# A change to a kernel

A Trainium2 kernel in raw Bass. Each change is traced through the code before it is run; then its result is given, and at the end why.

## The inputs

From the reference program:

~~~python
kernel_name = 'mk_conv_attn_hybrid_d4_conv_nhwc256_r4_23a715'
~~~

The reference program's inputs, by name, type and shape:

~~~text
x: float32 [4, 16, 16, 64]
L0_conv_wq: float32 [64, 8]
L0_conv_bq: float32 [8]
L0_conv_wk: float32 [64, 8]
L0_conv_bk: float32 [8]
L0_conv_wv: float32 [64, 64]
L0_conv_bv: float32 [64]
L0_conv_wo: float32 [64, 64]
L0_conv_bo: float32 [64]
L1_conv_wq: float32 [64, 64]
L1_conv_bq: float32 [64]
L1_conv_wk: float32 [64, 64]
L1_conv_bk: float32 [64]
L1_conv_wv: float32 [64, 64]
L1_conv_bv: float32 [64]
L1_conv_rpb: float32 [8, 13, 13]
L2_ffn_Wr: float32 [64, 8]
L2_ffn_br: float32 [8]
L2_ffn_W1: float32 [8, 64, 128]
L2_ffn_b1: float32 [8, 128]
L2_ffn_W2: float32 [8, 128, 64]
L2_ffn_b2: float32 [8, 64]
L2_ffn_gamma: float32 [64]
L2_ffn_beta: float32 [64]
L3_attn_att_w: float32 [192]
L3_attn_z_w: float32 [64, 128]
L3_attn_z_b: float32 [64]
L3_attn_r_w: float32 [64, 128]
L3_attn_r_b: float32 [64]
L3_attn_f_w: float32 [64, 128]
L3_attn_f_b: float32 [64]
L3_ffn_gate_w: float32 [64, 8]
L3_ffn_gate_b: float32 [8]
L3_ffn_w1: float32 [8, 64, 256]
L3_ffn_b1: float32 [8, 256]
L3_ffn_w2: float32 [8, 256, 64]
L3_ffn_b2: float32 [8, 64]
~~~

## The kernel

This version passes the check below. Parts that the changes do not touch are left out, as marked.

~~~python
from contextlib import ExitStack
import numpy as np
import concourse.bass as bass
from concourse import mybir
P = 128
B, HW, C = 4, 16, 64
N = HW * HW
TB = N // P
T = B * TB
C1 = C + 1
D0 = C // 8
# ... lines 12 to 22 stand in the diff
QUAD = 4
LAG = 3
PE_HEADS = (1, 4, 7)
E2, F2, TOPK = 8, 128, 2
CAP2 = float(-(-B * N * 5 // (4 * E2)))
E3, F3 = 8, 256
CAP3 = -(-B * N * 5 // (4 * E3))
SLOTS = E3 * CAP3
PAIRS = E3 // 2
TILES = SLOTS // P
GROUPS = ((0, 2), (2, 3), (3, 5))
# ... lines 34 to 42 left out
def columns(*pairs):
    at, where = 0, {}
    for name, width in pairs:
        where[name] = slice(at, at + width)
# ... lines 47 to 56 stand in the diff
        def sb(name, shape, dt=F32):
            return ctx.enter_context(nc.sbuf_tensor(name, shape, dt))
        sems = {}
        def sem(name):
            if name not in sems:
# ... lines 62 to 76 stand in the diff
            at = taken.get(id(mem), 0)
            size = int(np.prod(shape[1:]))
            taken[id(mem)] = at + size
            v = mem[0:shape[0], at:at + size]
            if len(shape) == 3:
                return v.rearrange("p (a b) -> p a b", a=shape[1])
            return v.rearrange("p (a b c) -> p a b c", a=shape[1], b=shape[2]) if len(shape) == 4 else v
        def view16(mem, *shape):
            at = taken.get(id(mem), 0)
            size = int(np.prod(shape[1:])) // 2
            taken[id(mem)] = at + size
            v = mem[0:shape[0], at:at + size].bitcast(BF16)
            if len(shape) == 3:
                return v.rearrange("p (a b) -> p a b", a=shape[1])
            return v.rearrange("p (a b c) -> p a b c", a=shape[1], b=shape[2]) if len(shape) == 4 else v
        biasQb = view16(half_mem, P, NH, TB * SPAN)
# ... lines 93 to 95 left out
        bias_rest = bias_mem[:, 0:pb].rearrange("p (h s) -> p h s", h=len(PE_HEADS))
        bias_part = bias_mem[:, pb:pb * 5 // 2].bitcast(BF16).rearrange("p (i h s) -> p i h s", i=3, h=len(PE_HEADS))
        mhalf = sb("mhalf", [P, T])
        ident = Cs[:, CST["ident"]]
# ... lines 100 to 109 left out
        X1 = sb("X1", [P, T, C])
        gn_st = sb("gn_st", [C, B, 6])
        gn_e = sb("gn_e", [C1, B, 2])
        gn_g = sb("gn_g", [C, 3 * B])
        gn_sq = sb("gn_sq", [C, B])
        gn_v = sb("gn_v", [C, B])
# ... lines 116 to 126 stand in the diff
        U1 = view(mid_mem, P, 3, TB * SPAN)
        P1 = view(mid_mem, P, 2 * QUAD, TB * SPAN)
        CT1 = view(mid_mem, P, 2, 512)
# ... lines 130 to 134 left out
        LN_STEPS = [("a", TB * b, TB) for b in range(B)] + \
# ... lines 136 to 143 left out
        XN = {s: sb("XN" + s, [P, T, C1]) for s in "abc"}
        XF = {s: sb("XF" + s, [C1, B * N]) for s in "ab"}
# ... lines 146 to 154 left out
        WAs = sb("WAs", [C1, WA_W])
        W2A = view(half_mem, P, E2, C)
        msum = sb("msum", [C, B])
        mean2 = sb("mean2", [C1, B])
# ... lines 159 to 162 left out
        loads1 = sb("loads1", [B, B])
        ones4 = sb("ones4", [B, P])
# ... lines 165 to 192 left out
        prefixb = sb("prefixb", [P, P], BF16)
# ... lines 194 to 207 left out
        twice = sb("twice", [P, C], F32R)
# ... lines 209 to 212 left out
        y3 = view(mid_mem, P, T, C)
        sat3 = view(mid_mem, P, T, C)
        top3 = view(mid_mem, P, T, C)
# ... lines 216 to 223 stand in the diff
                engine.wait_ge(sem("xn_act"), B // 2 * ON_ACT.index((s, half)) + b % (B // 2) + 1)
# ... lines 225 to 248 stand in the diff
                for k in range(2):
                    sp.dma_start(o_t[b + k], Y6[:, TB * (b + k):TB * (b + k) + TB, :]) \
                        .then_inc(sem("out_stored"), 16)
            sp.wait_ge(sem("out_stored"), 16 * B)
        @block.sync
        def _(sp):
            sp.dma_start(XT[:, :], xt).then_inc(sem("xt_landed"), 16)
# ... lines 256 to 270 stand in the diff
            sp.dma_start(W3s[:, :, :], w3).then_inc(sem("w3_landed"), 16)
            sp.dma_start(W2B[:, :, :, :], w2b).then_inc(sem("w2b_landed"), 16)
            final(sp)
        @block.gpsimd
        def _(pool):
            for k, (tile, value) in enumerate([
                    (VX[:, :, C:C1], 1.0), (XN1[C:C1, :], 1.0), (mhalf[:, :], -0.5),
                    (gn_e[C:C1, :, 0], 0.0), (gn_e[C:C1, :, 1], LN_EPS),
                    (V1[:, :, :, HD:VW], 0.0), (V1[:, :, :, HD:HD + 1], 1.0)]):
                if k:
                    pool.wait_ge(sem("pool_const"), k)
# ... lines 282 to 287 stand in the diff
                pool.wait_ge(sem("gn_v"), group + 1)
                pool.tensor_tensor(gn_r[:, columns], gn_v[:, columns], mhalf[0:C, columns], ALU.pow) \
                    .then_inc(sem("gn_rstd"), 1)
                pool.wait_ge(sem("gn_rstd"), group + 1)
                pool.tensor_tensor(gn_nb[:, columns], negated_mean, gn_r[:, columns], ALU.mult).then_inc(sem("gn_nb"), 1)
            group_scale(0, slice(0, 1), gn_g[:, 2:3])
            pool.wait_ge(sem("biasK_landed"), 16)
# ... lines 295 to 318 stand in the diff
                pool.wait_ge(sem("ln_ve"), n + 1)
                pool.tensor_tensor(ln_rs[s][:, t], ln_ve[s][:, t], mhalf[:, t], ALU.pow).then_inc(sem("ln_rs"), 1)
                if (s, half) in ON_ACT:
                    pool.wait_ge(sem("ln_rs"), n + 1)
                    pool.wait_ge(sem("ln_nm"), ON_ACT.index((s, half)) + 1)
                    pool.tensor_tensor(ln_nb[s][:, t], ln_nm[s][:, t], ln_rs[s][:, t], ALU.mult) \
                        .then_inc(sem("ln_nb"), 1)
            for b in range(B):
                for h in range(NH):
                    pool.wait_ge(sem("nm1"), b * NH + h + 1)
                    if b >= 2:
                        pool.wait_ge(sem("s1"), (b - 2) * NH + h + 1)
                    pool.tensor_tensor(
                        diag1[:, b % 2, h, :].rearrange("p (q k) -> p q k", q=TB),
# ... lines 333 to 338 stand in the diff
                rstd("a", b)
            pool.wait_ge(sem("x2_done"), B)
            pool.iota(iota_f[:, :], [[1, SLOTS]], base=1, channel_multiplier=0,
                      allow_small_or_imprecise_dtypes=True).then_inc(sem("later_const"), 1)
# ... lines 343 to 354 left out
            pool.tensor_tensor(SD[:, :, :], ident.unsqueeze(1).to_broadcast([P, T, P]),
                               sid[:, :].unsqueeze(2).to_broadcast([P, T, P]), ALU.mult).then_inc(sem("sd"), 1)
            for h in range(2):
# ... lines 358 to 362 left out
                pool.tensor_tensor(Y6[:, t, :], y3[:, t, :], X5[:, t, :], ALU.add).then_inc(sem("sum3"), 1)
        @block.tensor
        def _(pe):
            def keep_warm(n, idle):
                for _ in range(n):
                    pe.matmul(idle[:, :].rearrange("p (k q) -> p k q", k=4), onesb[:, :],
                              onesb[:, :].unsqueeze(1).to_broadcast([P, 4, P]), start=True, stop=True)
            pe.wait_ge(sem("onesb"), 1)
# ... lines 371 to 375 left out
            pe.wait_ge(sem("w0_landed"), 16)
# ... lines 377 to 395 left out
            pe.wait_ge(sem("scaled"), 1)
# ... lines 397 to 419 left out
            def attend0(b):
                pe.wait_ge(sem("pt0"), b + 1)
                if b == 0:
                    pe.wait_ge(sem("pool_const"), 1)
                    pe.wait_ge(sem("vx"), 1)
                if b < 2:
                    pe.wait_ge(sem("g0"), b + 3)
                else:
                    pe.wait_ge(sem("x1"), b - 1)
                for q in range(TB):
                    for k in range(TB):
                        last = pe.matmul(bank[2 + b % 2][:, q * C1:q * C1 + C1], S_PT[:, b, k, q * P:q * P + P],
                                         VX[:, TB * b + k, :], start=(k == 0), stop=(k == TB - 1))
                last.then_inc(sem("o0"), 1)
# ... lines 434 to 462 stand in the diff
            scores0(1)
            attend0(0)
            scores0(2)
            turn_x1(0)
            turn_p0(1)
            scores0(3)
            pair(0, 0, 1)
            turn_p0(2)
            attend0(1)
            attend0(2)
# ... lines 473 to 537 stand in the diff
                for k in range(TB):
                    for g in range(QUAD):
                        h = QUAD * half + g
# ... lines 541 to 545 left out
            def turn1(b):
# ... lines 547 to 549 left out
                for q in range(TB):
                    for g in range(2):
                        j = q * 2 + g
# ... lines 553 to 566 stand in the diff
                if m >= NH and m % NH == 2:
                    turn1(m // NH - 1)
# ... lines 569 to 573 left out
            def self_attention_c(lhs, hand_on, warm, middle):
                for i in range(B + 5):
                    keep_warm(warm.get(i, 0), bank[7])
                    if 0 <= i - 2 < B:
# ... lines 578 to 581 left out
                        scores(b, lhs, XF["c"]).then_inc(sem("att_s"), 1)
# ... lines 583 to 594 left out
                    if 0 <= i - 4 < B:
# ... lines 596 to 599 left out
                        attend(b, XN["c"], C1).then_inc(sem("att_ct_p"), 1)
                    if i >= 5:
                        hand_on(i - 5)
            def attend_a(b):
                pe.wait_ge(sem("a_exp"), b + 1)
                if b == 0:
                    pe.wait_ge(sem("later_const"), 1)
# ... lines 607 to 627 left out
                        pe.wait_ge(sem("later_const"), 3)
# ... lines 629 to 637 left out
            pe.wait_ge(sem("mean2"), 1)
            pe.wait_ge(sem("wa_landed"), 16)
# ... lines 640 to 688 left out
            def hand_on_c(b):
# ... lines 690 to 694 left out
                for q in range(TB):
                    c = slice(b * N + q * P, b * N + q * P + P)
                    dst = bank[b % 2][:, q * 3 * C:(q + 1) * 3 * C]
# ... lines 698 to 720 left out
            pe.wait_ge(sem("later_const"), 8)
# ... lines 722 to 738 left out
                    pe.wait_ge(sem("onesb"), 2)
# ... lines 740 to 744 left out
            def turn_y(group):
                first, end = GROUPS[group]
                if group == 0:
                    pe.wait_ge(sem("sb"), 2)
# ... lines 749 to 753 left out
            def scatter(group):
                first, end = GROUPS[group]
                pe.wait_ge(sem("yl"), group + 1)
# ... lines 757 to 764 left out
            for q in range(PAIRS + 1):
# ... lines 766 to 780 left out
                if q >= 1:
# ... lines 782 to 790 left out
                    for k in range(2):
                        for r in range(2):
                            last = pe.matmul(bank[f % 2][r * C:r * C + C, 0:CAP3], W2B[:, 2 * f + r, k, :],
                                             H3[:, (2 * f + r) % 4, k, :], start=(k == 0), stop=(k == 1),
                                             skip_group_check=True)
# ... lines 796 to 810 left out
        def _(act):
            act.dma_start(W8[:, :], w8).then_inc(sem("w8_landed"), 16)
            act.dma_start(W0s[:, :], w0).then_inc(sem("w0_landed"), 16)
# ... lines 814 to 822 stand in the diff
            def exp0(b):
                act.wait_ge(sem("nm0"), b + 1)
# ... lines 825 to 828 left out
            def turned_p0(b):
                act.wait_ge(sem("pt0_p"), b + 1)
                act.activation(S_PT[:, b, :, :].rearrange("p k q -> p (k q)"), bank[6 + b % 2][:, :], ACT.Copy) \
# ... lines 832 to 843 stand in the diff
                .then_inc(sem("vx"), 1)
            turned_p0(0)
            exp0(1)
            exp0(2)
            turned_p0(1)
# ... lines 849 to 870 stand in the diff
                    else:
                        act.wait_ge(sem("u1"), by_dve(n) + 1)
                        act.activation(P1[:, n % (2 * QUAD), :], U1[:, n % 3, :], ACT.Exp).then_inc(sem("p1"), 1)
                m = n - LAG - 1
                if m >= 0 and m % NH == NH - 1:
                    b = m // NH
                    act.wait_ge(sem("av1"), (b + 1) * NH // QUAD)
                    if b >= 2:
                        act.wait_ge(sem("turn1"), b - 1)
                    act.activation(CT1[:, b % 2, :], bank[4 + b % 2][:, :], ACT.Copy).then_inc(sem("ct1"), 1)
            def apply_act(s, src, half):
                act.wait_ge(sem("ln_nb"), ON_ACT.index((s, half)) + 1)
# ... lines 883 to 919 left out
            for i in range(B + 1):
# ... lines 921 to 924 left out
                if i >= 1:
                    b = i - 1
                    act.wait_ge(sem("a_s"), b + 1)
                    act.activation(S_PT[:, b, :, :].rearrange("p k q -> p (k q)"), bank[4 + b % 2][:, :], ACT.Exp,
                                   scale=float(C) ** -0.5).then_inc(sem("a_exp"), 1)
# ... lines 930 to 943 left out
            act.wait_ge(sem("pool_const"), 3)
# ... lines 945 to 974 left out
                act.activation(SB[:, h * 512:h * 512 + 512], bank[6 + h][:, :], ACT.Copy).then_inc(sem("sb"), 1)
# ... lines 976 to 978 left out
            def y_high(group):
                first, end = GROUPS[group]
# ... lines 981 to 984 left out
            for q in range(PAIRS + 1):
                for e in range(2 * q, min(2 * q + 2, E3)):
# ... lines 987 to 989 left out
                    act.activation(H3[:, e % 4, 0, :], UP3[0][e % 2][:, 0:CAP3], ACT.Relu,
                                   bias=Cs[:, CST["fb1"]][:, 2 * e:2 * e + 1]).then_inc(sem("h3"), 1)
                if q == PAIRS - 1:
                    y_high(0)
                if q >= 1:
                    f = q - 1
                    act.wait_ge(sem("down3"), f + 1)
                    act.activation(YT[:, f * CAP3:f * CAP3 + CAP3], bank[f % 2][:, 0:CAP3], ACT.Identity,
                                   bias=Cs[:, CST["fb2"]][:, f:f + 1]).then_inc(sem("yt"), 1)
# ... lines 999 to 1009 left out
            for h in range(2):
# ... lines 1011 to 1015 left out
                act.activation(wild3[:, t, :], y3[:, t, :], ACT.Abs, scale=0.0).then_inc(sem("wild3"), 1)
        @block.vector
        def _(dve):
            steps = [0]
            def counted(ins):
                steps[0] += 1
                ins.then_inc(sem("vector_step"), 1)
                return steps[0]
            def then(ins):
                dve.wait_ge(sem("vector_step"), counted(ins))
            dve.memset(onesb[:, :], 1.0).then_inc(sem("onesb"), 1)
            dve.wait_ge(sem("onesb"), 1)
            dve.tensor_copy(onesf[:, :], onesb[:, :]).then_inc(sem("onesb"), 1)
# ... lines 1029 to 1034 left out
            def update0(b):
                v = bank[2 + b % 2][:, 0:TB * C1].rearrange("p (q c) -> p q c", q=TB)
                dve.wait_ge(sem("o0"), b + 1)
                then(dve.reciprocal(rden[:, TB * b:TB * b + TB], v[:, :, C]))
                if b == 0:
                    dve.wait_ge(sem("x_landed"), 16)
                for q in range(TB):
                    t = TB * b + q
                    last = dve.scalar_tensor_tensor(
                        out=X1[:, t, :], in0=v[:, q, 0:C], scalar=rden[:, t:t + 1],
                        in1=X[:, t, :], op0=ALU.mult, op1=ALU.add)
# ... lines 1046 to 1069 stand in the diff
            maximum0(2)
            dve.wait_ge(sem("vector_step"), group_stats(0))
            then(dve.bn_aggr(gn_e[0:C, 0, :], gn_st[:, 0, :]))
            dve.scalar_tensor_tensor(out=gn_e[0:C, 0, 1:2], in0=gn_e[0:C, 0, 0:1], scalar=gn_e[0:C, 0, 0:1],
                                     in1=gn_e[0:C, 0, 1:2], op0=ALU.mult, op1=ALU.add).then_inc(sem("gn_e"), 1)
            group_variance(0, 0, 1)
# ... lines 1076 to 1097 stand in the diff
                                  bank[n % 2][:, 0:TB * SPAN].rearrange("p (q k) -> p q k", q=TB),
                                  AX.X, ALU.max, negate=True).then_inc(sem("nm1"), 1)
            def biased(n):
                dve.wait_ge(sem("s1"), n + 1)
# ... lines 1102 to 1111 left out
            def finish1_divide(b):
                v = bank[6][:, :].rearrange("p (j g w) -> p j g w", j=2 * TB, g=4)
                dve.wait_ge(sem("vector_step"), steps[0])
# ... lines 1115 to 1123 left out
            def blocks_of(s, k):
                n = LN_STEPS.index((s, k * T // 2, T // 2) if s != "a" else (s, TB * k, TB))
                first, blocks = LN_STEPS[n][1:]
                return range(first, first + blocks), n + 1
            def moments(s, src, ready, count, k):
                dve.wait_ge(sem(ready), count)
# ... lines 1130 to 1132 left out
            def aggregate(s, k):
                blocks, n = blocks_of(s, k)
                t = slice(blocks[0], blocks[-1] + 1)
                dve.wait_ge(sem("vector_step"), steps[0])
# ... lines 1137 to 1140 left out
                dve.tensor_scalar(ln_ve[s][:, t], ln_mv[s][:, t, 1], LN_EPS, None, ALU.add).then_inc(sem("ln_ve"), 1)
# ... lines 1142 to 1147 left out
            def apply(s, src, k):
                blocks, n = blocks_of(s, k)
                dve.wait_ge(sem("ln_mv"), n)
                dve.wait_ge(sem("ln_rs"), n)
                for t in blocks:
                    last = dve.tensor_scalar(XN[s][:, t, 0:C], src[:, t, :], ln_mv[s][:, t, 0:1], ln_rs[s][:, t:t + 1],
# ... lines 1154 to 1166 stand in the diff
                        finish1_reciprocal(b)
                    if step == 3:
                        finish1_divide(b)
# ... lines 1170 to 1181 left out
            def maxima_c(b):
                dve.wait_ge(sem("att_s"), b + 1)
                t = slice(TB * b, TB * b + TB)
                rows = bank[4 + b % 2][:, :].rearrange("p (q k) -> p q k", q=TB)
                dve.tensor_reduce(nmaxc[:, t], rows, AX.X, ALU.max, negate=True).then_inc(sem("att_nm"), 1)
# ... lines 1187 to 1208 left out
            dve.tensor_scalar(mean2[0:C, :], msum[:, :], 1.0 / N, None, ALU.mult).then_inc(sem("mean2"), 1)
# ... lines 1210 to 1213 left out
            dve.tensor_scalar(lg[:, 1, :], lg[:, 0, :], col[:, 2:3], None, ALU.mult).then_inc(sem("r_rw"), 1)
# ... lines 1215 to 1224 left out
            dve.tensor_scalar(col[:, 6:7], lg[:, 6, 0:1], -1.0, None, ALU.mult).then_inc(sem("r_nm"), 1)
# ... lines 1226 to 1318 left out
            rows = bank[4][:, 0:T * E3].rearrange("p (t e) -> p t e", t=T)
# ... lines 1320 to 1325 left out
            first = Cs[:, CST["first"]].rearrange("p (t e) -> p t e", t=T)
# ... lines 1327 to 1336 left out
            dve.tensor_copy(twice[:, :], Cs[:, CST["twice"]]).then_inc(sem("xl"), 1)
# ... lines 1338 to 1344 left out
            dve.wait_ge(sem("later_const"), 9)
# ... lines 1346 to 1357 left out
            dve.wait_ge(sem("sb"), 2)
# ... lines 1359 to 1364 left out
            def y_low(group):
                first, end = GROUPS[group]
                j = slice(2 * first, 2 * end)
                dve.wait_ge(sem("yh"), group + 1)
                dve.tensor_tensor(YHL[:, j, 1, :], TURN_Y[group][:, 0:(end - first) * P].rearrange("p (j c) -> p j c", c=C),
                                  YHL[:, j, 0, :].bitcast(F32), ALU.subtract).then_inc(sem("yl"), 1)
            for e in range(E3):
# ... lines 1372 to 1374 left out
                dve.tensor_scalar(H3[:, e % 4, 1, :], UP3[1][e % 2][:, 0:CAP3],
                                  Cs[:, CST["fb1"]][:, 2 * e + 1:2 * e + 2], 0.0, ALU.add, ALU.max).then_inc(sem("h3_v"), 1)
# ... lines 1377 to 1407 left out
def pack(pairs, where, rows, width):
    a = np.zeros((rows, width), np.float32)
    for name, value in pairs.items():
        a[:value.shape[0], where[name]] = value
# ... lines 1412 to 1420 stand in the diff
    start = np.array([window_start(i) for i in range(HW)])
    n = np.arange(N)
    i, j = n // HW, n % HW
# ... lines 1424 to 1432 left out
def kernel(**inputs):
# ... lines 1434 to 1437 left out
    pair = np.zeros((C1, C), np.float32)
    for c in range(C):
        pair[c, c // 2 * 2:c // 2 * 2 + 2] = 0.5
    pair[C] = 1.0
    tile, side = np.divmod(np.arange(TILES)[None], 2)
    s = p[:, None] + P * tile
    cst = pack({
# ... lines 1445 to 1448 left out
        "rev": np.tile(np.arange(E3, 0, -1, dtype=np.float32), (P, T)),
        "first": np.tile(np.arange(E3, dtype=np.float32) * CAP3, (P, T)),
        "expert": np.tile(np.arange(E3, dtype=np.float32), (P, T)),
# ... lines 1452 to 1457 stand in the diff
                         with_bias(a["L0_conv_wk"], a["L0_conv_bk"]).T], 1)
    wvT = np.zeros((C1, C1), np.float32)
    wvT[:C] = with_bias(a["L0_conv_wv"], a["L0_conv_bv"]).T
# ... lines 1461 to 1469 stand in the diff
    y3 = np.zeros((C1, C1), np.float32)
    y3[np.arange(C), np.arange(C)] = att[2 * C:]
    y3[C, :C] = att[C:2 * C]
# ... lines 1473 to 1475 left out
    wa = pack({
        "w1": np.concatenate([a["L2_ffn_W1"].transpose(1, 0, 2).reshape(C, E2 * F2),
                              a["L2_ffn_b1"].reshape(1, E2 * F2)]),
        "wr": with_bias(a["L2_ffn_Wr"], a["L2_ffn_br"]),
        "b2": a["L2_ffn_b2"].T,
        "y3": y3,
# ... lines 1482 to 1487 stand in the diff
        "w3": np.tile(a["L3_ffn_w1"].transpose(1, 0, 2), (2, 1, 1)),
        "w2a": a["L2_ffn_W2"].transpose(1, 0, 2),
        "w2b": a["L3_ffn_w2"].reshape(E3, 2, P, C).transpose(2, 0, 1, 3),
# ... lines 1491 to 1500 left out
~~~

## The check

Each version is built for the chip and then run in the instruction-level simulator with its race detector on. The run must end, and the outputs must be finite and agree with the reference within bounds. A version can fail by a data race, a semaphore race, a deadlock, NaN or inf, wrong values, a read of memory that it has not written, or a refusal by the build. The simulator fills memory that was never written with NaN and refuses most reads of bytes that still belong to an earlier tile. The race detector takes semaphore waits and drains, with what follows from them, as order. Queue order serves between TensorE's matmuls and transposes, except in the row-tile case below; on another engine it does not order a compute instruction's write after an earlier compute instruction's read, whatever the distance. It also counts as data races, when nothing orders them, two engines on one PSUM bank and 32-partition quadrant, reads included; two matmuls from different row tiles of one tiling mode into one bank and quadrant; and two Pool instructions in which different Q7 cores both read or both write the same 16 partitions, the cores being counted from each operand's start partition. A wait on an engine's compute instruction covers its earlier compute instructions. Most reads of SBUF or PSUM bytes last written under another tensor's name are refused, padding included.

## Change 1, to the kernel above

~~~diff
--- before.py
+++ after.py
@@ -12,11 +12,10 @@
 NH, HD, WIN = 8, 8, 7
 SPAN = (P // HW + WIN // 2) * HW
 OFF = (0, N - SPAN)
-NT = 9
-KS = NT * HD
+GROUP = 32
 VW = 32
 MASKED = -1e30
-WARM = {"update": 2, "group": 4, "scale": 6, "start": 9, "weights": 2, "stacks": 8, "b_norm": 12, "logits": 2, "loads": 4, "routing": 10,
+WARM = {"start": 9, "weights": 2, "b_norm": 12, "logits": 2, "loads": 4, "routing": 10,
         "selection": 11, "c_norm": 34, "c_steps": {1: 1, 2: 3, 3: 3}, "a_steps": {3: 4},
         "d_norm": 18, "d_norm_2": 2, "first_expert": 5, "slots": 9}
 AHEAD = 3
@@ -47,10 +46,10 @@
         at += width
     return where, at
 CST, CST_W = columns(("ident", P), ("prefix", P), ("pair", C), ("unpair", C), ("rev", T * E3),
-                     ("first", T * E3), ("slot", 10), ("expert", T * E3), ("fb1", E3 * 2), ("twice", C), ("fb2", PAIRS))
-W0, W0_W = columns(("wvT", C1), ("wo", C), ("wqk1", 2 * C), ("wv1", C))
+                     ("first", T * E3), ("slot", 10), ("expert", T * E3), ("fb1", E3 * 2), ("twice", C), ("fb2", PAIRS), ("half", 2))
+W0, W0_W = columns(("wvT", C1), ("wo", C))
 WA, WA_W = columns(("w1", E2 * F2), ("wr", E2), ("b2", E2), ("y3", C1), ("gx", 3 * C), ("ga", 3 * C),
-                   ("gate", E3))
+                   ("gate", E3), ("wq1", P), ("wk1", P), ("wv1", C))
 def hybrid_kernel(nc, x, xt, w8, w0, wa, w3, w2a, w2b, cst, bias_q, bias_k, lnw, out):
     ctx = ExitStack()
     with ctx:
@@ -62,15 +61,14 @@
                 sems[name] = ctx.enter_context(nc.semaphore(name))
             return sems[name]
         bank = [ctx.enter_context(nc.psum_tensor(f"bank{i}", [P, 512], F32)) for i in range(8)]
-        qk_parts = nc.dram_tensor("qk_parts", (B, 5, 2 * C, N), BF16, kind="Internal").ap()
         W8 = sb("W8", [D0, 2 * C1])
         W0s = sb("W0s", [C1, W0_W])
         Cs = sb("Cs", [P, CST_W])
         identb = sb("identb", [P, P], BF16)
         onesb = sb("onesb", [P, P], BF16)
         bias_mem = sb("bias_mem", [P, 2 * NH * TB * SPAN])
-        mid_mem = sb("mid_mem", [P, 7232 + (2 * QUAD - 3) * TB * SPAN])
-        half_mem = sb("half_mem", [P, 4992])
+        mid_mem = sb("mid_mem", [P, 6208 + (2 * QUAD - 3) * TB * SPAN])
+        half_mem = sb("half_mem", [P, 3456])
         stack_mem = sb("stack_mem", [P, B * NH * N])
         taken = {}
         def view(mem, *shape):
@@ -116,11 +114,8 @@
         gn_r = sb("gn_r", [C, B])
         gn_nb = sb("gn_nb", [C, B])
         XN1 = sb("XN1", [C1, B * N])
-        qkr = view(mid_mem, P, B * N)
-        part = view16(half_mem, P, 3, B * N)
-        words = B * NH * N // 2
-        QS, KSt = [stack_mem[0:KS, k * words:(k + 1) * words].bitcast(BF16)
-                   .rearrange("r (b h n) -> r b h n", b=B, h=NH) for k in range(2)]
+        Q1 = view(stack_mem, P, B, N)
+        K1 = view(stack_mem, P, B, 2, N)
         V1 = view(mid_mem, P, T, NH, VW)
         nm1 = sb("nm1", [P, B, NH, TB], BF16)
         diag1 = view16(half_mem, P, 2, NH, TB * P)
@@ -216,8 +211,10 @@
         wild3 = view(mid_mem, P, T, C)
         Y6 = view(mid_mem, P, T, C)
         table = sb("table", [1, 1])
+        def on_pe(n):
+            return n >= NH and n % NH in PE_HEADS
         def by_dve(n):
-            return n - sum(k % NH in PE_HEADS for k in range(n))
+            return n - sum(on_pe(k) for k in range(n))
         def normed(engine, s, b):
             half = b // (B // 2)
             if (s, half) in ON_ACT:
@@ -225,24 +222,11 @@
             else:
                 others = sum((s, h) in ON_ACT for h in range(half))
                 engine.wait_ge(sem(s + "_xn"), b + 1 - B // 2 * others)
-        QK_BANK = (4, 6, 5, 4)
+        X1T_BANK = (0, 5, 6, 7)
         UP3 = ((bank[3], bank[4]), (bank[5], bank[2]))
         TURN_Y = (bank[6], bank[3], bank[4])
         block = ctx.enter_context(nc.Block())
         o_t = out.rearrange("b (q p) c -> b p q c", p=P)
-        def store_parts(queue, b, parts, at):
-            queue.wait_ge(sem("qk_part"), 2 * b + parts - 1)
-            queue.dma_start(qk_parts[b, at:at + parts].rearrange("i r n -> r i n"), part[:, 0:parts, b * N:b * N + N]) \
-                .then_inc(sem(f"parts_stored{b}"), 16)
-        def load_stack(queue, b, pieces):
-            queue.wait_ge(sem(f"parts_stored{b}"), 2 * 16)
-            for kind, piece in pieces:
-                side, stack = (0, QS) if kind == "queries" else (1, KSt)
-                first = 0 if kind == "queries" else piece
-                stack = stack[3 * HD * piece:3 * HD * piece + 3 * HD]
-                rows = qk_parts[b, first:first + 3].rearrange("i (d s h) n -> s (i d) (h n)", d=HD, s=2)[side]
-                queue.dma_start(stack[:, b, :, :].rearrange("r h n -> r (h n)"), rows) \
-                    .then_inc(sem(f"stack_landed{b}"), 16)
         def final(sp):
             for b in range(0, B, 2):
                 sp.wait_ge(sem("y6"), b + 2)
@@ -256,15 +240,8 @@
             sp.dma_start(Cs[:, :], cst).then_inc(sem("cst_landed"), 16)
             sp.dma_start(X[:, :, :], x.rearrange("b (q p) c -> p (b q) c", p=P)).then_inc(sem("x_landed"), 16)
             sp.dma_start(biasQ[:, :, :], bias_q).then_inc(sem("biasQ_landed"), 16)
+            sp.dma_start(WAs[:, :], wa).then_inc(sem("wa_landed"), 16)
             sp.dma_start(biasK[:, :, :], bias_k).then_inc(sem("biasK_landed"), 16)
-            sp.dma_start(WAs[:, :], wa).then_inc(sem("wa_landed"), 16)
-            store_parts(sp, 0, 2, 3)
-            store_parts(sp, 0, 3, 0)
-            load_stack(sp, 0, [("keys", 1), ("queries", 0), ("queries", 1)])
-            for b in range(1, B):
-                store_parts(sp, b, 2, 3)
-                store_parts(sp, b, 3, 0)
-                load_stack(sp, b, [(kind, piece) for piece in range(3) for kind in ("queries", "keys")])
             sp.wait_ge(sem("x2_done"), B)
             sp.dma_start(W2A[:, :, :], w2a).then_inc(sem("w2a_landed"), 16)
             sp.dma_start(gb[:, :, :], lnw.unsqueeze(0).to_broadcast([P, 2, C])).then_inc(sem("gb_landed"), 16)
@@ -282,6 +259,14 @@
                 pool.memset(tile, value).then_inc(sem("pool_const"), 1)
             pool.wait_ge(sem("cst_landed"), 16)
             pool.tensor_copy(identb[:, :], ident).then_inc(sem("pool_const"), 1)
+            for k, (tile, value) in enumerate([
+                    (XN["a"][:, :, C:C1], 1.0), (XN["c"][:, :, C:C1], 1.0), (XF["a"][C:C1, :], 1.0),
+                    (XF["b"][C:C1, :], 1.0),
+                    (mean2[C:C1, :], 1.0), (ones4[:, :], 1.0), (loads1[:, :], float(N))]):
+                if k:
+                    pool.wait_ge(sem("later_const"), k)
+                pool.memset(tile, value).then_inc(sem("later_const"), 1)
+            pool.tensor_copy(prefixb[:, :], Cs[:, CST["prefix"]]).then_inc(sem("later_const"), 1)
             pool.wait_ge(sem("biasQ_landed"), 16)
             pool.tensor_copy(biasQb[:, :, :], biasQ[:, :, :]).then_inc(sem("pool_const"), 1)
             def group_scale(group, columns, negated_mean):
@@ -295,24 +280,9 @@
             pool.wait_ge(sem("pool_const"), 9)
             some_heads = slice(PE_HEADS[0], NH, PE_HEADS[1] - PE_HEADS[0])
             pool.tensor_copy(bias_part[:, 0, :, :], biasK[:, some_heads, :]).then_inc(sem("bias_part"), 1)
-            pool.wait_ge(sem("qk_part"), 2)
             pool.wait_ge(sem("bias_part"), 1)
             pool.tensor_tensor(bias_rest[:, :, :], biasK[:, some_heads, :], bias_part[:, 0, :, :], ALU.subtract) \
                 .then_inc(sem("bias_part"), 1)
-            group_scale(1, slice(1, B), gn_g[:, 2 * B + 1:3 * B])
-            pool.wait_ge(sem("bias_part"), 2)
-            pool.tensor_copy(bias_part[:, 1, :, :], bias_rest[:, :, :]).then_inc(sem("bias_part"), 1)
-            pool.wait_ge(sem("bias_part"), 3)
-            pool.tensor_tensor(bias_part[:, 2, :, :], bias_rest[:, :, :], bias_part[:, 1, :, :], ALU.subtract) \
-                .then_inc(sem("bias_part"), 1)
-            for k, (tile, value) in enumerate([
-                    (XN["a"][:, :, C:C1], 1.0), (XN["c"][:, :, C:C1], 1.0), (XF["a"][C:C1, :], 1.0),
-                    (XF["b"][C:C1, :], 1.0),
-                    (mean2[C:C1, :], 1.0), (ones4[:, :], 1.0), (loads1[:, :], float(N))]):
-                if k:
-                    pool.wait_ge(sem("later_const"), k)
-                pool.memset(tile, value).then_inc(sem("later_const"), 1)
-            pool.tensor_copy(prefixb[:, :], Cs[:, CST["prefix"]]).then_inc(sem("later_const"), 1)
             def rstd(s, half=0):
                 n = LN_STEPS.index((s, half * T // 2, T // 2) if s != "a" else (s, TB * half, TB))
                 t = slice(LN_STEPS[n][1], LN_STEPS[n][1] + LN_STEPS[n][2])
@@ -333,6 +303,15 @@
                         identb[:, :].unsqueeze(1).to_broadcast([P, TB, P]),
                         nm1[:, b, h, :].unsqueeze(2).to_broadcast([P, TB, P]), ALU.mult) \
                         .then_inc(sem("diag1"), 1)
+                    if b == 0 and h == 3:
+                        group_scale(1, slice(1, B), gn_g[:, 2 * B + 1:3 * B])
+                    if b == 0 and h == 5:
+                        pool.wait_ge(sem("bias_part"), 2)
+                        pool.tensor_copy(bias_part[:, 1, :, :], bias_rest[:, :, :]).then_inc(sem("bias_part"), 1)
+                    if b == 0 and h == 7:
+                        pool.wait_ge(sem("bias_part"), 3)
+                        pool.tensor_tensor(bias_part[:, 2, :, :], bias_rest[:, :, :], bias_part[:, 1, :, :],
+                                           ALU.subtract).then_inc(sem("bias_part"), 1)
                     if h == 6 and b >= 2:
                         rstd("a", b - 2)
             for b in range(2, B):
@@ -434,29 +413,33 @@
             def turn_x1(b):
                 pe.wait_ge(sem("x1"), b + 1)
                 for q in range(TB):
-                    last = pe.transpose(bank[b][0:C, q * P:q * P + P], X1[:, TB * b + q, :], ident)
+                    last = pe.transpose(bank[X1T_BANK[b]][0:C, q * P:q * P + P], X1[:, TB * b + q, :], ident)
                 last.then_inc(sem("x1t_p"), 1)
             def pair(group, first, count):
                 pe.wait_ge(sem("gn_e"), group + 1)
                 if group == 0:
                     pe.wait_ge(sem("pool_const"), 5)
                 at = N + 3 * first
-                pe.matmul(bank[0][0:C, at:at + 2 * count], Cs[0:C1, CST["pair"]],
+                dst = bank[X1T_BANK[group * (B - 1)]]
+                pe.matmul(dst[0:C, at:at + 2 * count], Cs[0:C1, CST["pair"]],
                           gn_e[:, first:first + count, :].rearrange("c b k -> c (b k)"), start=True, stop=True)
-                pe.matmul(bank[0][0:C, at + 2 * count:at + 3 * count], Cs[0:C, CST["unpair"]],
+                pe.matmul(dst[0:C, at + 2 * count:at + 3 * count], Cs[0:C, CST["unpair"]],
                           gn_e[0:C, first:first + count, 0], start=True, stop=True).then_inc(sem("gn_pair"), 1)
             def project(b):
-                if b == 2:
-                    pe.wait_ge(sem("xn1_v"), 1)
-                else:
-                    pe.wait_ge(sem("xn1"), min(b, 2) + 1)
+                pe.wait_ge(sem("xn1"), b + 1)
                 if b == 0:
                     pe.wait_ge(sem("pool_const"), 7)
-                    pe.wait_ge(sem("scaled"), 2)
-                if b == 3:
-                    pe.wait_ge(sem("qk_rest"), 1)
-                pe.matmul(bank[QK_BANK[b]][:, 0:N], W0s[:, W0["wqk1"]], XN1[:, b * N:b * N + N],
-                          start=True, stop=True).then_inc(sem("qk_p"), 1)
+                    pe.wait_ge(sem("wa_landed"), 16)
+                k_bank, q_bank, at = (6, 4, 0) if b == 0 else (X1T_BANK[b], X1T_BANK[b], N)
+                pe.matmul(bank[k_bank][:, 0:N], WAs[:, WA["wk1"]], XN1[:, b * N:b * N + N],
+                          start=True, stop=True).then_inc(sem("k1_p"), 1)
+                pe.matmul(bank[q_bank][:, at:at + N], WAs[:, WA["wq1"]], XN1[:, b * N:b * N + N],
+                          start=True, stop=True).then_inc(sem("q1_p"), 1)
+            def values1(first, end, to):
+                for t in range(first, end):
+                    last = pe.matmul(to[:, t * C:t * C + C], XN1[:, t * P:t * P + P], WAs[:, WA["wv1"]],
+                                     start=True, stop=True)
+                last.then_inc(sem("v1_p"), 1)
             scores0(0)
             values0()
             turn_p0(0)
@@ -473,65 +456,86 @@
             project(0)
             turn_p0(3)
             turn_x1(1)
-            turn_x1(2)
-            attend0(3)
-            keep_warm(WARM["update"], bank[7])
-            turn_x1(3)
-            keep_warm(WARM["group"], bank[7])
-            pair(1, 1, 3)
-            keep_warm(WARM["scale"], bank[7])
-            project(1)
-            project(2)
-            project(3)
-            for t in range(T):
-                last = pe.matmul(bank[7][:, t * C:t * C + C], XN1[:, t * P:t * P + P], W0s[:, W0["wv1"]],
-                                 start=True, stop=True)
-            last.then_inc(sem("v1_p"), 1)
-            def max_scores(b, h):
+            pe.wait_ge(sem("x1"), 3)
+            values1(0, TB, bank[2])
+            def head_rows(h):
+                return slice(GROUP * (h % QUAD), GROUP * (h % QUAD) + GROUP)
+            def max_bias(b, h):
                 n = b * NH + h
                 if n == 0:
-                    keep_warm(WARM["stacks"], bank[0])
-                if h == 0:
-                    pe.wait_ge(sem(f"stack_landed{b}"), 6 * 16)
-                    if b == 0:
-                        pe.wait_ge(sem("pool_const"), 9)
+                    pe.wait_ge(sem("pool_const"), 9)
                 if n >= 2:
                     pe.wait_ge(sem("nm1"), n - 1)
                 for q in range(TB):
-                    dst = bank[n % 2][:, q * SPAN:q * SPAN + SPAN]
-                    pe.matmul(dst, QS[:, b, h, q * P:q * P + P], KSt[:, b, h, OFF[q]:OFF[q] + SPAN],
-                              start=True, stop=False)
-                    last = pe.matmul(dst, identb[:, :], biasQb[:, h, q * SPAN:q * SPAN + SPAN],
-                                     start=False, stop=True)
-                last.then_inc(sem("mx1"), 1)
-            def exact_scores(b, h):
+                    pe.matmul(bank[n % 2][:, q * SPAN:q * SPAN + SPAN], identb[:, :],
+                              biasQb[:, h, q * SPAN:q * SPAN + SPAN], start=(q == 0), stop=False, skip_group_check=True)
+            def keys_ready(b, h):
+                if h == 0 and b == 0:
+                    pe.wait_ge(sem("q1"), 1)
+                if h % QUAD == 0:
+                    pe.wait_ge(sem("k1"), 2 * b + h // QUAD + 1)
+                    if b >= 1:
+                        pe.wait_ge(sem("q1"), b + 1)
+            def max_product(b, h, q):
+                n = b * NH + h
+                r = head_rows(h)
+                return pe.matmul(bank[n % 2][:, q * SPAN:q * SPAN + SPAN], Q1[r, b, q * P:q * P + P],
+                                 K1[r, b, h // QUAD, OFF[q]:OFF[q] + SPAN], start=False, stop=(q == TB - 1),
+                                 skip_group_check=True)
+            def exact_biases(b, h):
                 n = b * NH + h
                 pe.wait_ge(sem("diag1"), n + 1)
+                if n == 0:
+                    pe.wait_ge(sem("v1"), 1)
                 if n >= 2:
-                    if (n - 2) % NH in PE_HEADS:
+                    if on_pe(n - 2):
                         pe.wait_ge(sem("p1"), n - 1)
                     else:
                         pe.wait_ge(sem("u1"), by_dve(n - 2) + 1)
-                if n == PE_HEADS[0]:
+                if n == 1:
+                    pe.wait_ge(sem("x1"), B)
+                if n == NH + PE_HEADS[0]:
                     pe.wait_ge(sem("bias_part"), 4)
                 for k in range(TB):
                     span = slice(k * SPAN, k * SPAN + SPAN)
                     dst = bank[2 + n % 2][:, span]
-                    pe.matmul(dst, KSt[:, b, h, k * P:k * P + P], QS[:, b, h, OFF[k]:OFF[k] + SPAN],
-                              start=True, stop=False)
-                    if h in PE_HEADS:
+                    pe.matmul(dst, onesb[:, :], diag1[:, b % 2, h, OFF[k]:OFF[k] + SPAN],
+                              start=(k == 0), stop=False, skip_group_check=True)
+                    if on_pe(n):
                         for i in range(3):
                             pe.matmul(dst, identb[:, :], bias_part[:, i, PE_HEADS.index(h), span],
-                                      start=False, stop=False)
-                    last = pe.matmul(dst, onesb[:, :], diag1[:, b % 2, h, OFF[k]:OFF[k] + SPAN],
-                                     start=False, stop=True)
-                last.then_inc(sem("s1"), 1)
+                                      start=False, stop=False, skip_group_check=True)
+            def exact_product(b, h, k):
+                n = b * NH + h
+                r = head_rows(h)
+                return pe.matmul(bank[2 + n % 2][:, k * SPAN:k * SPAN + SPAN], K1[r, b, h // QUAD, k * P:k * P + P],
+                                 Q1[r, b, OFF[k]:OFF[k] + SPAN], start=False, stop=(k == TB - 1),
+                                 skip_group_check=True)
+            def max_scores(b, h):
+                max_bias(b, h)
+                keys_ready(b, h)
+                for q in range(TB):
+                    last = max_product(b, h, q)
+                last.then_inc(sem("mx1"), 1)
+            def both_scores(n):
+                here = divmod(n, NH)
+                ahead = divmod(n + AHEAD, NH)
+                if n + AHEAD < B * NH:
+                    max_bias(*ahead)
+                    keys_ready(*ahead)
+                exact_biases(*here)
+                for i in range(TB):
+                    if n + AHEAD < B * NH:
+                        mx = max_product(*ahead, i)
+                    ex = exact_product(*here, i)
+                if n + AHEAD < B * NH:
+                    mx.then_inc(sem("mx1"), 1)
+                ex.then_inc(sem("s1"), 1)
             def attend1(quad):
                 b, half = divmod(quad, NH // QUAD)
                 pe.wait_ge(sem("p1"), QUAD * (quad + 1))
-                if quad == 0:
-                    pe.wait_ge(sem("v1"), 1)
-                    pe.wait_ge(sem("qk_rest"), B)
+                if b == 1 and half == 0:
+                    pe.wait_ge(sem("v1"), 2)
                 if half == 0 and b >= 2:
                     pe.wait_ge(sem("ct1"), b - 1)
                 c0 = half * N
@@ -553,14 +557,26 @@
                         last = pe.transpose(bank[6][:, j * P:j * P + P],
                                             CT1[:, b % 2, g * N + q * P:g * N + q * P + P], ident)
                 last.then_inc(sem("turn1"), 1)
-            for n in range(AHEAD):
-                max_scores(n // NH, n % NH)
+            max_scores(0, 0)
+            attend0(3)
+            turn_x1(2)
+            max_scores(0, 1)
+            turn_x1(3)
+            max_scores(0, 2)
             for n in range(B * NH + LAG):
-                b, h = divmod(n, NH)
-                if b < B:
-                    if n + AHEAD < B * NH:
-                        max_scores((n + AHEAD) // NH, (n + AHEAD) % NH)
-                    exact_scores(b, h)
+                if n < B * NH:
+                    both_scores(n)
+                if n == 0:
+                    pair(1, 1, 3)
+                if n == 3:
+                    project(1)
+                if n == 6:
+                    project(2)
+                if n == 8:
+                    project(3)
+                if n == 10:
+                    pe.wait_ge(sem("k1"), 2 * B)
+                    values1(TB, T, bank[7])
                 m = n - LAG
                 if m >= 0 and m % QUAD == QUAD - 1:
                     attend1(m // QUAD)
@@ -814,9 +830,6 @@
             act.wait_ge(sem("a0"), 1)
             act.activation(A0[:, :], bank[6][0:C1, 0:C1], ACT.Copy, scale=float(D0) ** -0.5) \
                 .then_inc(sem("scaled"), 1)
-            act.wait_ge(sem("w0_landed"), 16)
-            wq = W0s[:, W0["wqk1"]].rearrange("c (d s h) -> c d s h", d=HD, s=2)[:, :, 0, :]
-            act.activation(wq, wq, ACT.Copy, scale=float(HD) ** -0.5).then_inc(sem("scaled"), 1)
             for b in range(B):
                 act.wait_ge(sem("g0_p"), b + 1)
                 act.activation(G0[:, b * N:b * N + N], bank[b][0:C1, 0:N], ACT.Copy).then_inc(sem("g0"), 1)
@@ -832,12 +845,22 @@
                     .then_inc(sem("pt0"), 1)
             def normed0(b):
                 act.wait_ge(sem("gn_nb"), min(b, 1) + 1)
-                act.activation(XN1[0:C, b * N:b * N + N], bank[b][0:C, 0:N], ACT.Identity,
+                act.activation(XN1[0:C, b * N:b * N + N], bank[X1T_BANK[b]][0:C, 0:N], ACT.Identity,
                                bias=gn_nb[:, b:b + 1], scale=gn_r[:, b:b + 1]).then_inc(sem("xn1"), 1)
-            def high_part(b):
-                act.wait_ge(sem("qk_p"), b + 1)
-                act.activation(part[:, 0, b * N:b * N + N], bank[QK_BANK[b]][:, 0:N], ACT.Copy) \
-                    .then_inc(sem("part_high"), 1)
+            def keys1(b):
+                act.wait_ge(sem("k1_p" if b == 0 else "q1_p"), b + 1)
+                for s in range(2):
+                    act.activation(K1[:, b, s, :], bank[6 if b == 0 else X1T_BANK[b]][:, 0:N], ACT.Copy,
+                                   scale=Cs[:, CST["half"]][:, s:s + 1]).then_inc(sem("k1"), 1)
+            def queries1(b):
+                act.wait_ge(sem("q1_p"), b + 1)
+                act.activation(Q1[:, b, :], bank[X1T_BANK[b]][:, N:2 * N], ACT.Copy, scale=float(HD) ** -0.5) \
+                    .then_inc(sem("q1"), 1)
+            def values1(first, end, of):
+                act.wait_ge(sem("v1_p"), 1 + (first > 0))
+                act.activation(V1[:, first:end, :, 0:HD],
+                               of[:, first * C:end * C].rearrange("p (t h d) -> p t h d", t=end - first, h=NH),
+                               ACT.Copy).then_inc(sem("v1"), 1)
             exp0(0)
             act.wait_ge(sem("vx_p"), 1)
             act.activation(VX[:, :, 0:C], bank[7][:, :].rearrange("p (t c) -> p t c", t=T), ACT.Copy) \
@@ -849,22 +872,31 @@
             turned_p0(2)
             normed0(0)
             exp0(3)
-            high_part(0)
+            keys1(0)
             turned_p0(3)
-            load_stack(act, 0, [("keys", 0), ("keys", 2), ("queries", 2)])
-            normed0(1)
-            normed0(3)
-            for b in range(1, B):
-                high_part(b)
-            act.wait_ge(sem("v1_p"), 1)
-            act.activation(V1[:, :, :, 0:HD],
-                           bank[7][:, :].rearrange("p (t h d) -> p t h d", t=T, h=NH), ACT.Copy).then_inc(sem("v1"), 1)
+            values1(0, TB, bank[2])
             for n in range(B * NH + LAG + 2):
                 b, h = divmod(n, NH)
                 if b < B:
                     if n >= 2 * QUAD and n % QUAD == 0:
                         act.wait_ge(sem("av1"), n // QUAD - 1)
-                    if h in PE_HEADS:
+                    if n == 2:
+                        normed0(1)
+                    if n == 4:
+                        queries1(1)
+                        keys1(1)
+                        normed0(2)
+                    if n == 6:
+                        normed0(3)
+                    if n == 8:
+                        queries1(2)
+                        keys1(2)
+                    if n == 10:
+                        queries1(3)
+                        keys1(3)
+                    if n == 12:
+                        values1(TB, T, bank[7])
+                    if on_pe(n):
                         act.wait_ge(sem("s1"), n + 1)
                         act.activation(P1[:, n % (2 * QUAD), :], bank[2 + n % 2][:, 0:TB * SPAN], ACT.Exp) \
                             .then_inc(sem("p1"), 1)
@@ -1046,24 +1078,19 @@
                 last.then_inc(sem("x1"), 1)
             def group_stats(b):
                 dve.wait_ge(sem("x1t_p"), b + 1)
-                return counted(dve.bn_stats(gn_st[:, b, :], bank[b][0:C, 0:N]))
+                return counted(dve.bn_stats(gn_st[:, b, :], bank[X1T_BANK[b]][0:C, 0:N]))
             def group_variance(group, first, count):
                 t = slice(first, first + count)
                 at = 3 * first
                 dve.wait_ge(sem("gn_pair"), group + 1)
-                then(dve.tensor_copy(gn_g[:, at:at + 3 * count], bank[0][0:C, N + at:N + at + 3 * count]))
+                then(dve.tensor_copy(gn_g[:, at:at + 3 * count], bank[X1T_BANK[group * (B - 1)]][0:C, N + at:N + at + 3 * count]))
                 means = gn_g[:, at:at + 2 * count].rearrange("c (b k) -> c b k", k=2)
                 then(dve.tensor_tensor(gn_sq[:, t], means[:, :, 0], gn_g[:, at + 2 * count:at + 3 * count], ALU.mult))
                 dve.tensor_tensor(gn_v[:, t], means[:, :, 1], gn_sq[:, t], ALU.add).then_inc(sem("gn_v"), 1)
-            def lower_parts(b):
-                c = slice(b * N, b * N + N)
-                dve.wait_ge(sem("part_high"), b + 1)
-                dve.tensor_tensor(qkr[:, c], bank[QK_BANK[b]][:, 0:N], part[:, 0, c], ALU.subtract) \
-                    .then_inc(sem("qk_rest"), 1)
-                dve.wait_ge(sem("qk_rest"), b + 1)
-                dve.tensor_copy(part[:, 1, c], qkr[:, c]).then_inc(sem("qk_part"), 1)
-                dve.wait_ge(sem("qk_part"), 2 * b + 1)
-                dve.tensor_tensor(part[:, 2, c], qkr[:, c], part[:, 1, c], ALU.subtract).then_inc(sem("qk_part"), 1)
+            def queries1(b):
+                dve.wait_ge(sem("q1_p"), b + 1)
+                dve.tensor_scalar(Q1[:, b, :], bank[4][:, 0:N], float(HD) ** -0.5, None, ALU.mult) \
+                    .then_inc(sem("q1"), 1)
             maximum0(0)
             maximum0(1)
             update0(0)
@@ -1076,22 +1103,8 @@
             maximum0(3)
             update0(1)
             update0(2)
+            queries1(0)
             group_stats(1)
-            lower_parts(0)
-            group_stats(2)
-            update0(3)
-            dve.wait_ge(sem("vector_step"), group_stats(3))
-            for b in range(1, B):
-                last = dve.bn_aggr(gn_e[0:C, b, :], gn_st[:, b, :])
-            then(last)
-            then(dve.tensor_tensor(gn_sq[:, 1:B], gn_e[0:C, 1:B, 0], gn_e[0:C, 1:B, 0], ALU.mult))
-            dve.tensor_tensor(gn_e[0:C, 1:B, 1], gn_e[0:C, 1:B, 1], gn_sq[:, 1:B], ALU.add).then_inc(sem("gn_e"), 1)
-            group_variance(1, 1, B - 1)
-            dve.wait_ge(sem("gn_nb"), 2)
-            dve.tensor_scalar(XN1[0:C, 2 * N:3 * N], bank[2][0:C, 0:N], gn_r[:, 2:3], gn_nb[:, 2:3],
-                              ALU.mult, ALU.add).then_inc(sem("xn1_v"), 1)
-            for b in range(1, B):
-                lower_parts(b)
             def maxima(n):
                 dve.wait_ge(sem("mx1"), n + 1)
                 dve.tensor_reduce(nm1[:, n // NH, n % NH, :],
@@ -1154,13 +1167,24 @@
                                              ALU.subtract, ALU.mult)
                     if t % TB == TB - 1:
                         last.then_inc(sem(s + "_xn"), 1)
-            for n in range(AHEAD):
-                maxima(n)
+            maxima(0)
+            update0(3)
+            group_stats(2)
+            maxima(1)
+            dve.wait_ge(sem("vector_step"), group_stats(3))
+            for b in range(1, B):
+                last = dve.bn_aggr(gn_e[0:C, b, :], gn_st[:, b, :])
+            then(last)
+            then(dve.tensor_tensor(gn_sq[:, 1:B], gn_e[0:C, 1:B, 0], gn_e[0:C, 1:B, 0], ALU.mult))
+            dve.tensor_tensor(gn_e[0:C, 1:B, 1], gn_e[0:C, 1:B, 1], gn_sq[:, 1:B], ALU.add).then_inc(sem("gn_e"), 1)
+            maxima(2)
             for n in range(B * NH + 5):
                 if n + AHEAD < B * NH:
                     maxima(n + AHEAD)
-                if n < B * NH and n % NH not in PE_HEADS:
+                if n < B * NH and not on_pe(n):
                     biased(n)
+                if n == 0:
+                    group_variance(1, 1, B - 1)
                 b, step = (n - 4) // NH - 1, (n - 4) % NH
                 if b >= 0:
                     if step == 2:
@@ -1412,9 +1436,10 @@
     return a
 def with_bias(w, b):
     return np.concatenate([w, b[None, :]], 0)
-def feature_side_head(wq, wk):
-    both = [w.reshape(-1, NH, HD).swapaxes(1, 2) for w in (wq, wk)]
-    return np.stack(both, 2).reshape(-1, 2 * NH * HD)
+def by_row_group(w):
+    groups = np.zeros((w.shape[0], QUAD, GROUP // HD, HD), np.float32)
+    groups[:, :, 0:NH // QUAD, :] = w.reshape(-1, NH // QUAD, QUAD, HD).swapaxes(1, 2)
+    return groups.reshape(-1, P)
 def bias_tables(rpb):
     q = np.full((P, NH, TB, SPAN), MASKED, np.float32)
     k = np.full((P, NH, TB, SPAN), MASKED, np.float32)
@@ -1452,6 +1477,7 @@
         "fb1": a["L3_ffn_b1"].reshape(E3, 2, P).transpose(2, 0, 1).reshape(P, E3 * 2),
         "twice": np.tile(np.eye(C, dtype=np.float32), (2, 1)),
         "fb2": a["L3_ffn_b2"].reshape(PAIRS, 2 * C).T,
+        "half": (p[:, None] % GROUP // HD == np.arange(2)[None]).astype(np.float32),
         "slot": ((s // CAP3 * 2 + side) * CAP3 + s % CAP3 + 1).astype(np.float32),
     }, CST, P, CST_W)
     w8 = np.concatenate([with_bias(a["L0_conv_wq"], a["L0_conv_bq"]).T,
@@ -1461,9 +1487,6 @@
     wvT[C, C] = 1.0
     w0 = pack({
         "wvT": wvT, "wo": with_bias(a["L0_conv_wo"], a["L0_conv_bo"]),
-        "wqk1": feature_side_head(with_bias(a["L1_conv_wq"].T, a["L1_conv_bq"]),
-                                  with_bias(a["L1_conv_wk"].T, a["L1_conv_bk"])),
-        "wv1": with_bias(a["L1_conv_wv"].T, a["L1_conv_bv"]),
     }, W0, C1, W0_W)
     bias_q, bias_k = bias_tables(a["L1_conv_rpb"])
     att = a["L3_attn_att_w"]
@@ -1482,6 +1505,9 @@
         "gx": with_bias(gw[:, :C].T, gbias),
         "ga": gw[:, C:].T,
         "gate": with_bias(a["L3_ffn_gate_w"], a["L3_ffn_gate_b"]),
+        "wq1": by_row_group(with_bias(a["L1_conv_wq"].T, a["L1_conv_bq"])),
+        "wk1": by_row_group(with_bias(a["L1_conv_wk"].T, a["L1_conv_bk"])),
+        "wv1": with_bias(a["L1_conv_wv"].T, a["L1_conv_bv"]),
     }, WA, C1, WA_W)
     arrays = {
         "x": a["x"].reshape(B, N, C), "xt": with_bias(a["x"].reshape(B * N, C).T, np.ones(B * N, np.float32)), "w8": w8, "w0": w0, "wa": wa,
~~~

### Trace

**Step 1. Hunks.**
- Constants: `GROUP = 32`; `W0` loses wqk1/wv1, `WA` gains wq1/wk1/wv1, `CST` gains "half".
- Memory: `mid_mem` −1024 words, `half_mem` −1536, DRAM `qk_parts` gone; `Q1`, `K1` become views of `stack_mem`.
- Helpers: `on_pe`, `by_dve`, `X1T_BANK = (0, 5, 6, 7)`.
- SP: part stores and stack loads gone, `WAs` loaded earlier.
- Pool: later_const memsets earlier; group_scale(1) and bias parts 1, 2 move inside the diag1 loop.
- PE: `turn_x1`, `pair`, `project`, `values1` on new banks; scores split into a bias pass and row-group products; `both_scores`.
- ACT: `keys1`, `queries1`, `values1`, spread over the loop.
- DVE: `queries1(0)`; maxima and group statistics interleaved.
- Host: `by_row_group`, "half".

**Step 2. Space and views.** Phase-1 `half_mem`: biasQb 8·352/2 = 1408 plus diag1 2·8·256/2 = 2048, total 3456, the new size exactly. Removing `part` frees 1536 and removing `qkr` frees 1024 of `mid_mem`, each matching its shrinkage. `Q1` takes 1024 words and `K1` 2048 of 8192 in `stack_mem`. Would a later view overflow now that `taken` advances for stack_mem? `W2A` is a view of `half_mem` after it is full, so some reset of `taken` must stand in the omitted lines; its form is not visible.

**Step 3. Packing.** Head h = 4s+g goes to column 32g+8s+d. `half[p, s]` is 1 where p%32//8 == s, so `K1[:, b, s]` keeps one head per group and zeros the other. The 32-row product at rows 32(h%4) with slot h//4 is q_h·k_h. The scale HD^-0.5 is on Q only, both in DVE `queries1(0)` and ACT `queries1(b)`. Values agree with the old ones up to rounding.

**Step 4. Is accumulation right?** The q=0 bias matmul has `start=True` and clears the bits of the 2 KiB bank over four quadrants. The q=1 bias at columns 176..351 finds clear bits and overwrites. The products then add on set bits. The exact side has the same form: onesb·diag1 for k=0 starts, k=1 overwrites, then parts and products add. No second start occurs before `stop`.

**Step 5. Row tiles.** In trip n the products alternate between group (n+3)%4 in bank (n+3)%2 and group n%4 in bank 2+n%2. At n=0: group 3 into bank 1, group 0 into bank 2. Different row tiles, different banks. The next tile into bank 2 is head 2, whose bias pass waits `u1` ≥ 1, after s1 of head 0. Bank 1's next user, head 5, waits `nm1` ≥ 4. The 128-row bias pass and the 32-row product share a bank, but are not two row tiles of one tiling mode. Starts 0/32/64/96 are the legal ones in the Trainium skill's TensorE page; no tile position is written out, so 96 rests on the builder deriving it.

**Step 6. Early banks.** project(0) writes 6 and 4 after `xn1` ≥ 1; normed0(0) on ACT follows turned_p0(2) (bank 6) and exp0(2) (bank 4). turn_x1(1) writes bank 5 after turn_p0(3), which consumes exp0(3)'s result (its wait is not shown). values1 writes bank 2 after `x1` ≥ 3. max_scores(0,0) writes bank 0 after normed0(0), which follows the gn_g copy.

Can turn_x1(2) overwrite bank 6 while the second keys1(0) reads it? keys_ready waited only `k1` ≥ 1. But attend0(3) waits `pt0` ≥ 4, and turned_p0(3) comes after keys1(0) on ACT, so both reads are covered. turn_x1(3) into bank 7 waits `x1` 4, which follows the same instruction.

**Step 7. Loop banks.** exact_biases(0) waits `v1` 1 before bank 2; n=1 waits `x1` 4 before bank 3. pair(1) puts columns 259..267 in bank 7 after `gn_e` 2, hence after group_stats(3). project(3) overwrites them only after `xn1` 4, which follows gn_nb 2 and the copy. project(1) on bank 5 waits `xn1` 2; ACT reads it at n=4. attend1(2) on bank 5 waits `p1` 12. turn1(0) on bank 6 follows `ct1` 1, later on ACT than queries1/keys1(2). values1(2..7) on bank 7 waits `k1` 8.

**Step 8. Startup deadlock?** DVE queries1(0) needs project(0), which needs normed0(0): available. maxima(0) needs mx1 1, before attend0(3) on PE. update0(3), turn_x1(2), group_stats(2), max_scores(0,1), maxima(1), turn_x1(3), group_stats(3), max_scores(0,2) unwind in that order.

**Step 9. Loop deadlock?** both_scores(0) needs nm1 2 and diag1 1. DVE trip 0: maxima(3), biased(0), then gn_pair 2 from PE after both_scores(0). Pool stops at h=3 for gn_v 2, with diag1 at 4; PE needs diag1 5 only in trip 4. ACT trip 2 gets gn_nb 2; PE project(1) in trip 3 gets `xn1` 2. ACT trip 4 gets q1_p 2; PE trip 5 (head 8 ahead) asks `k1` 3, `q1` 2. PE trip 6 asks `xn1` 3, done in ACT trip 4; trip 8 asks 4, done in ACT trip 6. ACT trip 8 asks av1 1 (PE trip 6). PE trip 10 asks `k1` 8 from ACT trip 10, whose previous exponential needs s1 10. Trip 13 (head 16 ahead) asks k1 5, q1 3, given in ACT trip 8. The last trips, 29..31, add no maxima; LAG trips only attend.

**Step 10. Counts and semaphores.** `bias_part` reaches 4 at Pool h=7; PE asks at n=9, the first `on_pe` head. `by_dve(9)` = 9, `by_dve(10)` = 9, so u1 counts match DVE's skipping. `q1` is raised first by DVE, then by ACT only after project(1), which PE issues after its wait on q1 1: one increment per threshold. `v1`: attend1(2) in trip 14 asks 2; ACT gives it in trip 12. later_const still gives 8, then 9 with the iota.

**Step 11. New reads.** `WAs` is waited in project(0). `Cs["half"]` on ACT: `k1_p` follows PE work using `Cs["pair"]`, so the load is ordered through PE, whose first wait on it is in omitted lines. Pool's moved memsets with start partition 64 stay chained by `later_const` waits. bias_rest overlays biasQ's bytes only if biasQ sits first; either way `pool_const` 9 precedes it. biased(n) for heads 1, 4, 7 of b=0 reads biasK, which Pool only reads. The omitted biased lines cannot be checked for the U1 ring; a `p1`-based wait would hold.

**Step 12. Weighing.** No fault follows from the printed lines. The riskiest new access is turn_x1(2) over keys1(0)'s bank 6, closed by `pe.wait_ge(sem("pt0"), b + 1)` in attend0(3). Remaining doubts are the builder's handling of start partition 96 and the omitted reset of `taken`. The forecast is a pass.

Verdict before the run: it passes the check (chance of passing: 73 in 100).

### Result

The version passed the check. It also gave the right result on a Trainium2 chip.

## Why change 1 passed

A near version failed with a data race:

~~~text
PsumBankConflict: PSUM bank conflict (core 0): PE WRITE(bank2) and the earlier DVE READ(bank2) both use PSUM bank 2, partitions 0-31, and nothing orders them: the earlier instruction is DVE instruction #22 and engine PE is only synchronized with DVE instructions through #19.
[cut]
~~~

From that version to this one:

~~~diff
--- before.py
+++ after.py
@@ -457,4 +457,5 @@
             turn_p0(3)
             turn_x1(1)
+            pe.wait_ge(sem("x1"), 3)
             values1(0, TB, bank[2])
             def head_rows(h):
~~~

The tightest spot is `values1(0, TB, bank[2])` on PE. Bank 2 still holds the output of `attend0(2)`, which DVE reads in `update0(2)` through `v = bank[2 + b % 2]`: a reciprocal, then two `scalar_tensor_tensor` instructions. The preceding `turn_x1(1)` waits only for `x1` 2, so it covers DVE through `update0(1)`. The added `pe.wait_ge(sem("x1"), 3)` waits for the increment on the last instruction of `update0(2)`, and a wait on an engine's compute instruction covers its earlier compute instructions.

The near version lacks only that line. Its message has PE writing bank 2 with DVE synchronized through #19, while the read is #22. The gap of three matches `update0(2)`'s three instructions, so #22 is likely its last `scalar_tensor_tensor`; the message gives no names. The rule comes from the message and the check: two engines on one bank and quadrant need an order. The Trainium skill's PSUM page makes the same pair a hazard on the chip; the near version's chip behaviour is not run.

The trace in hindsight. The forecast was right. Step 6 decided it: "values1 writes bank 2 after `x1` ≥ 3" is the closing line, though the step never names `update0(2)` as the reader it protects against. Step 12 put the main risk at `turn_x1(2)` over bank 6; that access is indeed closed by `pt0` 4, since `turned_p0(3)` follows `keys1(0)` on ACT, but the near failure lay at bank 2. The result settles the doubts about start partition 96 and about the omitted reset of `taken`. Steps 2, 6, 11 and 12 leaned partly on left-out lines: the reset, the `exp0` banks and waits, the wait on the constants' load, and the body of `biased` with its U1 ring.

To carry over. When a change gives a PSUM bank to a new matmul, name the last reader of the bank's old contents on the other engine and check that a wait before the matmul covers that reader, for instance by reaching its own count or that of a later compute instruction of its engine; here `x1` 2 was one block short and `x1` 3 sufficed.
